# A change to a kernel

A Trainium2 kernel in Tile. Each change is traced through the code before it is run; then its result is given, and at the end why.

## The inputs

From the reference program:

~~~python
kernel_name = 'mk_sandwich_d1_jaxref_r4_e464f4'
def setup_inputs(seed: int=0):
    np.random.seed(seed)
    _w = jnp.asarray
    def _L0_attn_setup():
        import jax, jax.numpy as jnp
        import numpy as np
        EPS = 1e-06
        N_HEADS = 16
        def _stable_softmax(x):
            x_max = jax.lax.stop_gradient(jnp.max(x, axis=-1, keepdims=True))
            exp_x = jnp.exp(jnp.clip(x - x_max, -50.0, 50.0))
            return exp_x / (jnp.sum(exp_x, axis=-1, keepdims=True) + EPS)
        key = jax.random.key(seed)
        k1, k2, k3 = jax.random.split(key, 3)
        B, S, D = (2, 512, 256)
        x = jax.random.normal(k1, (B, S, D), dtype=jnp.float32)
        Wqkv = jax.random.normal(k2, (3 * D, D), dtype=jnp.float32) * 0.02
        Wout = jax.random.normal(k3, (D, D), dtype=jnp.float32) * (0.02 / np.sqrt(2))
        return {'x': x, 'Wqkv': Wqkv, 'Wout': Wout}
    _L0_attn_in = _L0_attn_setup()
    def _L0_ffn_setup():
        import jax, jax.numpy as jnp
        import numpy as np
        D_IN, D_HID = (256, 1024)
        def _ternary(key, shape):
            return jax.random.randint(key, shape, -1, 2).astype(jnp.float32)
        def _tlin(x, w, s):
            return jnp.einsum('bsi,oi->bso', x, w) * s
        key = jax.random.key(seed)
        ks = jax.random.split(key, 12)
        inv = lambda fan: 1.0 / np.sqrt(fan).astype(np.float32)
        return {'x': jax.random.normal(ks[0], (4, 512, D_IN), dtype=jnp.float32), 'w1_w': _ternary(ks[1], (D_HID, D_IN)), 'w1_s': jax.random.uniform(ks[2], (D_HID,), dtype=jnp.float32) * inv(D_IN), 'w2_w': _ternary(ks[3], (D_HID, D_IN)), 'w2_s': jax.random.uniform(ks[4], (D_HID,), dtype=jnp.float32) * inv(D_IN), 'h1_w': _ternary(ks[5], (D_HID, D_HID)), 'h1_s': jax.random.uniform(ks[6], (D_HID,), dtype=jnp.float32) * inv(D_HID), 'h2_w': _ternary(ks[7], (D_HID, D_HID)), 'h2_s': jax.random.uniform(ks[8], (D_HID,), dtype=jnp.float32) * inv(D_HID), 'w3_w': _ternary(ks[9], (D_IN, D_HID)), 'w3_s': jax.random.uniform(ks[10], (D_IN,), dtype=jnp.float32) * inv(D_HID)}
    _L0_ffn_in = _L0_ffn_setup()
    _d = {'L0_attn_x': _L0_attn_in['x'], 'L0_attn_Wqkv': _L0_attn_in['Wqkv'], 'L0_attn_Wout': _L0_attn_in['Wout'], 'L0_ffn_w1_w': _L0_ffn_in['w1_w'], 'L0_ffn_w1_s': _L0_ffn_in['w1_s'], 'L0_ffn_w2_w': _L0_ffn_in['w2_w'], 'L0_ffn_w2_s': _L0_ffn_in['w2_s'], 'L0_ffn_h1_w': _L0_ffn_in['h1_w'], 'L0_ffn_h1_s': _L0_ffn_in['h1_s'], 'L0_ffn_h2_w': _L0_ffn_in['h2_w'], 'L0_ffn_h2_s': _L0_ffn_in['h2_s'], 'L0_ffn_w3_w': _L0_ffn_in['w3_w'], 'L0_ffn_w3_s': _L0_ffn_in['w3_s']}
    _x0 = _d['L0_attn_x']
    _d['L0_attn_x'] = jax.random.normal(jax.random.fold_in(jax.random.key(seed), 1), (4, 1024, 256), dtype=_x0.dtype)
    del _x0
    return _d
~~~

## The kernel

This version passes the check below. Parts that the changes do not touch are left out, as marked.

~~~python
import math
from collections import deque
from contextlib import ExitStack
import concourse.bass as bass
import concourse.tile as tile
from concourse import mybir
from concourse.masks import make_identity
from concourse._compat import with_exitstack
F32 = mybir.dt.float32
F32R = mybir.dt.float32r
BF16 = mybir.dt.bfloat16
I32 = mybir.dt.int32
# ... lines 13 to 16 left out
P = 128
HEADS = 16
DH = 16
SLOT = 32
HPG = P // SLOT
NG = HEADS // HPG
# ... lines 23 to 35 left out
NQ = 512
WIDE = 1024
TPQ = NQ // P
SLOTS = 4
@with_exitstack
def tile_attention_ffn_block(ctx: ExitStack, tc: tile.TileContext, x, wqk, wv, wo, w1, w1s, w2, w2s, h1, h1s, h2, h2s, w3, w3s, out):
    nc = tc.nc
    B, S, D = x.shape
    bad = ctx.enter_context(tc.tile_pool(name="flag", bufs=1)).tile([1, 1], I32, name="bad")
    tile_fast(tc, x, wqk, wv, wo, w1, w1s, w2, w2s, h1, h1s, h2, h2s, w3, w3s, out, bad)
    failed = nc.values_load(bad[0:1, 0:1], min_val=0, max_val=1 << 24)
    with tc.If(failed > 0):
        tile_general(tc, x, wqk, wv, wo, w1, w1s, w2, w2s, h1, h1s, h2, h2s, w3, w3s, out)
class Step:
    def __init__(self, run, gap=0, tensor=True, heavy=False, work=0):
        self.run, self.gap, self.tensor, self.heavy, self.work = run, gap, tensor, heavy, work
# ... lines 52 to 81 stand in the diff
        rstd, nb = shifted
        self.nc.scalar.activation(o, t, AF.Identity, bias=nb[:, i : i + 1], scale=rstd[:, i : i + 1])
    def apply(self, o, t, stats, i):
        mv, rstd = stats
        self.nc.vector.tensor_scalar(o, t, mv[:, i, 0:1], rstd[:, i : i + 1], ALU.subtract, ALU.mult)
@with_exitstack
def tile_fast(ctx: ExitStack, tc: tile.TileContext, x, wqk, wv, wo, w1, w1s, w2, w2s, h1, h1s, h2, h2s, w3, w3s, out, bad):
    nc = tc.nc
    B, S, D = x.shape
    HID = w1.shape[1]
    DC = D // P
    HC = HID // P
    NT = S // P
    NH = S // NQ
    HPT = P // DH
    GPT = HPT // HPG
    const = ctx.enter_context(tc.tile_pool(name="const", bufs=1))
    xpool = ctx.enter_context(tc.tile_pool(name="x", bufs=1))
    small = ctx.enter_context(tc.tile_pool(name="small", bufs=3))
    dram = ctx.enter_context(tc.tile_pool(name="rounded", bufs=1, space=bass.MemoryType.DRAM))
    shuffle = ctx.enter_context(tc.tile_pool(name="shuffle", bufs=2, space=bass.MemoryType.DRAM))
    xs = [xpool.tile([P, NT, D], F32, tag=f"x{b}", name=f"x{b}") for b in range(B)]
    assert EARLY == NH * P
    def pieces(h, view):
        t, n = NH + (TPQ - 1) * h, TPQ * h
        return (slice(n, n + 1), view[:, h : h + 1, :]), (slice(n + 1, n + TPQ), view[:, t : t + TPQ - 1, :])
    def load_x(b, halves=range(NH)):
        view = x[b].rearrange("(t p) d -> p t d", p=P)
# ... lines 110 to 118 left out
    nc.scalar.activation(small.tile([P, 1], F32, tag="warm", name="warm", bufs=1), ones, AF.Exp)
    norms = Norms(nc, const, small)
    weights = {"w1": w1, "w2": w2, "w3": w3, "h1": h1, "h2": h2}
    rows_at_once = {n: WIDE // w.shape[1] for n, w in weights.items()}
    square = ("h1", "h2")
    blocks = [(n, c) for n, w in weights.items() if n not in square for c in range(0, w.shape[0] // P, rows_at_once[n])]
    corners = [(n, c, x) for n in square for c in range(HC // 2) for x in range(2)]
    counts = sum(w.shape[0] * w.shape[1] for w in weights.values()) // (P * WIDE)
    misses = const.tile([P, counts + B * 2], F32, name="misses")
# ... lines 128 to 133 left out
    both = ctx.enter_context(tc.tile_pool(name="both", bufs=1))
    ps = ctx.enter_context(tc.tile_pool(name="ps", bufs=3, space=PSUM))
    ps_acc = ctx.enter_context(tc.tile_pool(name="ps_acc", bufs=1, space=PSUM))
    ps_misc = ctx.enter_context(tc.tile_pool(name="ps_misc", bufs=1, space=PSUM))
    with ExitStack() as actx, ExitStack() as rctx:
# ... lines 139 to 155 left out
        def load_rest():
            def load(out, in_):
                return lambda: nc.sync.dma_start(out=out, in_=in_)
# ... lines 159 to 183 left out
        work = actx.enter_context(tc.tile_pool(name="work", bufs=2, side="right"))
        def misc(name):
            return ps_misc.tile([P, NQ], F32, tag="misc", name=name)
        def round_weights(n, c):
            st = {}
            def rows(w):
                return w[c * P : (c + rows_at_once[n]) * P, :].rearrange("(i p) d -> p i d", p=P)
            def load():
                st["w"] = work.tile([P, WIDE], F32, tag="w", name="w", bufs=1)
                nc.gpsimd.dma_start(out=st["w"].rearrange("p (i d) -> p i d", i=rows_at_once[n]), in_=rows(weights[n]))
            def cast():
                st["r"] = work.tile([P, WIDE], F32R, tag="wr", name="wr", bufs=1)
                nc.gpsimd.tensor_copy(st["r"], st["w"])
                nc.gpsimd.dma_start(out=rows(rounded[n]).bitcast(F32), in_=st["r"].bitcast(F32).rearrange("p (i d) -> p i d", i=rows_at_once[n]))
# ... lines 198 to 202 left out
            def load():
                st["w"] = work.tile([P, WIDE], F32, tag="w", name="w", bufs=1)
                rows = weights[n].rearrange("(j c p) (i x n) -> c x p j i n", j=2, p=P, i=2, x=2)[c, x]
                for j in range(2):
                    nc.gpsimd.dma_start(out=st["w"].rearrange("p (j i n) -> p j i n", j=2, i=2)[:, j], in_=rows[:, j])
            def store(r, k0, k1):
                nc.gpsimd.dma_start(
                    out=factors[n][k0:k1, :, c, x * half : (x + 1) * half].rearrange("k p n -> p k n").bitcast(F32),
                    in_=r.bitcast(F32).rearrange("p (k n) -> p k n", n=half)[:, : k1 - k0],
                )
# ... lines 213 to 231 left out
        def to_scalar(o, i, scale=1.0):
            nc.scalar.activation(o, i, AF.Copy, scale=scale)
        def to_vector(o, i, scale=1.0):
# ... lines 235 to 239 left out
            def gather(h, i):
                def run():
                    st["mv", h] = norms.gather(rows(h)[i : i + 2], i, st.get(("mv", h)))
                return run
            def root(h):
                def run():
                    st["ln", h] = norms.root(st["mv", h])
                return run
            def apply(h, i0):
                def run():
                    if i0 == 0:
                        st["xn"] = work.tile([P, TPQ, D], F32, tag="xn", name="xn", bufs=1)
                    for i in range(i0, i0 + 2):
                        norms.apply(st["xn"][:, i, :], rows(h)[i], st["ln", h], i)
                return run
            def transposes(h, c):
                def run():
                    if h == c == 0:
                        st["xT"] = work.tile([P, DC, S], F32, tag="xT", name=f"xT_{b}", bufs=1)
                    pt = space(f"pt_{b}_{h}_{c}")
                    for i in range(TPQ):
                        nc.tensor.transpose(pt[:, i * P : (i + 1) * P], st["xn"][:, i, c * P : (c + 1) * P], ident)
                    copy(st["xT"][:, c, h * NQ : (h + 1) * NQ], pt)
                return run
            def values(t0):
                def run():
                    pv = space(f"pv_{b}_{t0}").rearrange("p (t d) -> p t d", d=D)
                    for i in range(2):
                        for c in range(DC):
                            by_slots(pv[:, i, :], st["xT"][:, c, (t0 + i) * P : (t0 + i + 1) * P], wv_sb[:, c, :], start=c == 0, stop=c == DC - 1)
                    copy(cv[:, t0 : t0 + 2, :], pv)
# ... lines 271 to 283 left out
                def run():
                    sq = st["sq", w, m] = work.tile([P, NQ], BF16, tag="sq", name="sq", bufs=2)
                    hi = cq[w, m, "hi"][:, h * NQ : (h + 1) * NQ].bitcast(F32)
                    nc.vector.tensor_mul(sq, hi, hi)
# ... lines 288 to 292 left out
                        st["sum"] = work.tile([P, DC], F32, tag="sum", name="sum", bufs=2)
                        st["sum2"] = work.tile([P, DC], BF16, tag="sum2", name="sum2", bufs=2)
                    t = st["sum"][:, m : m + 1]
                    nc.vector.tensor_reduce(t, cq[1, m, "hi"].bitcast(F32), AX.X, ALU.add)
# ... lines 297 to 299 left out
                def run():
                    pn = space(f"pn_{b}_{m}_{h}")
                    for w in range(2):
                        nc.tensor.matmul(pn[SLOT * (2 * m + w) : SLOT * (2 * m + w + 1), :], heads_bf, st["sq", w, m], start=True, stop=True)
                    own = slice(2 * SLOT * m, 2 * SLOT * (m + 1))
                    nc.vector.tensor_reduce(st["norm"][own, TPQ * h : TPQ * (h + 1)], pn[own, :].rearrange("p (t n) -> p t n", n=P), AX.X, ALU.max)
# ... lines 306 to 343 left out
            def copy(u, j, n):
                def run(queue):
                    k = "hi" if (j // 2 == 0 if w == 0 else j % 2 == 0) else "lo"
                    r = (g % GPT) * HPG * DH + (2 * u + n) * DH
                    o = n * ROWS + j * DH
                    queue.dma_start(out=stacks[w, i, u][o : o + DH, c0:c1].bitcast(F32), in_=cq[w, m, k][r : r + DH, c0:c1].bitcast(F32))
                return run
# ... lines 351 to 355 left out
        def stack(b, g):
# ... lines 357 to 360 left out
            steps = few([lambda copy=copy: copy(nc.sync) for w in (1, 0) for copy in copies(g, w)], 4 if g < GPT or later["qk1"] == b else 6)
            steps[0].ready = lambda: g < GPT or later["qk1"] == b
            return steps + [Step(done, 0, False)]
        def slots(b, g, t0=0, t1=NT):
            def run():
                nc.gpsimd.tensor_copy(
                    vaug[g % 2][:, t0:t1, :, 0:DH], cv[:, t0:t1, HPG * DH * g : HPG * DH * (g + 1)].rearrange("p t (h e) -> p t h e", e=DH)
                )
                slotted[g % 2] = b, g, t1
            return run
        stacked, slotted, outstanding = [None] * 2, [None] * 2, []
        tiles = [(b, g, h, c, u) for b in range(B) for g in range(NG) for h in range(NH) for c in range(NT) for u in range(2)]
# ... lines 373 to 423 left out
        def divide_last(g, h, o, top):
            def run():
                both = ps.tile([P, 2, NQ], F32, tag="big", name="po")
# ... lines 427 to 434 left out
            return [Step(run, 1)]
        def ending(b, h, copy):
            st = {}
            def transposes(c):
                def run():
                    if c == 0:
                        st["oT"] = work.tile([P, DC, NQ], F32, tag="oT", name=f"oT_{b}_{h}", bufs=1)
                        st["y"] = (both if h else work).tile([P, TPQ, D], F32, tag="y", name=f"y_{b}_{h}", bufs=1)
# ... lines 443 to 445 left out
                    copy(st["oT"][:, c, :], pt)
                return run
            def project(t0):
                def run():
                    py = misc(f"py_{b}_{h}_{t0}").rearrange("p (t d) -> p t d", d=D)
                    for i in range(2):
                        for c in range(DC):
                            by_slots(py[:, i, :], st["oT"][:, c, (t0 + i) * P : (t0 + i + 1) * P], wo_sb[:, c, :], start=c == 0, stop=c == DC - 1)
                    (copy if b == B - 1 else to_scalar)(st["y"][:, t0 : t0 + 2, :], py)
                return run
            def gather(i):
                def run():
                    st["mv"] = norms.gather([st["y"][:, j, :] for j in range(i, i + 2)], i, st.get("mv"))
                return run
            def root():
# ... lines 461 to 468 stand in the diff
                    xr = xs[b][:, h * TPQ + i : h * TPQ + i + 2, :]
                    nc.vector.tensor_add(xr, xr, st["y"][:, i : i + 2, :])
                return run
            steps = [Step(transposes(c), 1, work=1) for c in range(DC)] + [Step(project(t), 2, heavy=True) for t in range(0, TPQ, 2)]
            tail = (
                [Step(gather(i), 1, False, work=1.6) for i in range(0, TPQ, 2)] + [Step(root, 0, False, work=0.3)]
                + [Step(apply(i), 1, False, work=1.2) for i in range(0, TPQ, 2)] + [Step(residual(i), 1, False, work=1) for i in range(0, TPQ, 2)]
            )
            if b < B - 1:
                return steps + [Step(lambda: side.add(tail), 0, False)]
            return steps + ([Step(open_ffn, 0, False)] if h == NH - 1 else []) + tail
        class Side:
            def __init__(self):
                self.first, self.rest, self.slot = [], [], 0
                self.room = 0.0
                self.tired = False
            def add(self, steps, first=False):
                chain = [list(steps), self.slot]
                (self.first if first else self.rest).append(chain)
                return chain
            def due(self, chain, slot, free):
                step = chain[0][0] if chain[0] else None
                if not step or slot - chain[1] < step.gap or step.tensor and not free:
                    return None
                return step if step.ready() and not (step.patient and self.tired) else None
            def next_tensor(self, slot):
                for steps, at in self.first + self.rest:
                    steps = list(steps)
                    while step := self.due((steps, at), slot, True):
                        if step.tensor:
                            return step
                        at = slot
                        steps.pop(0)
            def next_is_heavy(self):
                step = self.next_tensor(self.slot + 1)
                return step is not None and step.heavy
            def take(self, room=math.inf, spare=0.0):
                self.slot += 1
                free, heavy = True, False
                step = self.next_tensor(self.slot)
                self.room = min(self.room, 0.5) + room - (step.work - step.heavy if step else 0)
                for chain in self.first + self.rest:
                    while (step := self.due(chain, self.slot, free)) and (step.tensor or not step.work or self.room > spare):
# ... lines 512 to 514 left out
                        free = free and not step.tensor
# ... lines 516 to 518 left out
            def flush(self):
                while any(c[0] for c in self.first + self.rest):
                    self.take()
        side = Side()
# ... lines 523 to 528 left out
        def begin(b):
            if b + 1 < B:
# ... lines 531 to 537 left out
                steps = norm[0] + norm[1] + xt[0]
# ... lines 539 to 551 left out
        def unit_end(b, g, h):
# ... lines 553 to 557 left out
            if g == NG - 1:
                last = ending(b, h, to_scalar if (b, h) == (B - 1, NH - 1) else to_vector)
# ... lines 560 to 565 left out
            n, at = g + 2, b
            if n >= NG:
                n, at = n - NG, b + 1
# ... lines 569 to 580 left out
            elif g == NG - 3:
# ... lines 582 to 587 left out
                second[-DC].ready = lambda: not outstanding
                side.add([Step(lambda: None, 3, False)] + prepare(0, to_vector) + second)
            if g == NG - 1:
                begin(b + 1)
        spare = [cq[w, m, k] for m in range(DC) for w in range(2) for k in ("hi", "lo")]
# ... lines 593 to 595 left out
        halves_of = [(b, h) for b in range(B) for h in range(NH)]
        free = deque()
        ffn = {}
        order = (0, 1, 4, 5, 2, 3, 6)
# ... lines 600 to 602 left out
        def load_factor(q):
            if q >= B * 2 * len(order):
                return
            n, k = square[q // len(order) % 2], order[q % len(order)]
            for i, t in enumerate(ring_of[q % SLOTS]):
                nc.sync.dma_start(out=t.bitcast(F32), in_=factors[n][k, :, 2 * i : 2 * i + 2, :].bitcast(F32))
        def open_ffn():
            actx.close()
            fb = ctx.enter_context(tc.tile_pool(name="fb", bufs=1, side="right", reuse_waits="tile"))
            free.extend((fb, f"b{i}") for i in range(14))
            w3_sb = fb.tile([P, HC, D], F32R, name="w3_sb")
# ... lines 614 to 627 stand in the diff
            def rows():
                return [xs[b][:, t, :] for t in range(h * TPQ, (h + 1) * TPQ)]
            def apply(i0):
                def run():
                    if i0 == 0:
                        st["xn"] = both.tile([P, TPQ, D], F32, tag="y", name=f"fxn_{n}", bufs=1)
                        if b:
                            st["to"] = norms.shift(st["ln"])
                    for i in range(i0, i0 + 2):
                        (norms.scale if b else norms.apply)(st["xn"][:, i, :], rows()[i], st["to" if b else "ln"], i)
                return run
            def transposes(c):
                def run():
                    pt = misc(f"fpt_{n}_{c}")
                    for i in range(TPQ):
                        nc.tensor.transpose(pt[:, i * P : (i + 1) * P], st["xn"][:, i, c * P : (c + 1) * P], ident)
                    hi, lo = (t[:, c, :] for t in x_in[h])
# ... lines 645 to 654 stand in the diff
                self.t = self.at[0].tile([P, 2, NQ], dtype, tag=self.at[1], name=name, bufs=1)
            def release(self):
                free.append(self.at)
        class Operand:
            def __init__(self, raw, drop=()):
                self.raw, self.hi, self.lo, self.drop = raw, [None] * 2, [None] * 2, drop
            def high(self, i):
                self.hi[i] = Half("hi", F32R)
                nc.scalar.copy(self.hi[i].t, self.raw[i].t)
            def low(self, i):
                self.lo[i] = Half("lo", F32R)
                nc.vector.tensor_sub(self.lo[i].t, self.raw[i].t, self.hi[i].t.bitcast(F32))
                if self.drop:
                    self.raw[i].release()
            def pairs(self, c):
                return [half[c // 2].t[:, c % 2, :] for half in (self.hi, self.lo)]
            def release(self):
                for half in self.hi + self.lo:
                    half.release()
        def subtract(o, a, b):
            nc.vector.tensor_sub(o.t, a.t, b.t)
        def gated(x, steps):
            for h in range(NH):
                for m in range(HC):
                    i, c = m // (HC // 2), m % (HC // 2)
                    if c % 2 == 0:
                        x.setdefault((i, h), []).append(Half("g"))
# ... lines 682 to 693 left out
        class Layer:
            def __init__(self, x, corner, low):
                self.x = x
                self.b11, self.b21, self.b22, self.b12 = (x[at] for at in ((0, 0), (1, 0), (1, 1), (0, 1)))
                self.t2 = []
                self.moving = [corner, low] + [Operand(raw, True) for raw in (self.t2, self.b12, self.b21, self.b11, self.b22)]
                self.moving[2].drop = False
                self.out = {}
            def t1(self, i):
                return lambda: subtract(self.b11[i], self.b12[i], self.b11[i])
            def make2(self, i):
                def run():
                    self.t2.append(Half("t2"))
                    subtract(self.t2[i], self.b22[i], self.b11[i])
                return run
            def make4(self, i):
                def run():
                    subtract(self.b21[i], self.b21[i], self.t2[i])
                    self.t2[i].release()
                return run
            def make3(self, i):
                return lambda: subtract(self.b12[i], self.b22[i], self.b12[i])
            def high(self, k, i):
                return lambda: self.moving[k].high(i)
            def low(self, k, i):
# ... lines 719 to 738 stand in the diff
                        m = HC // 2 * i + 2 * r + j
                        nc.scalar.activation(o.t[:, j, :], (o.t if src is None else src)[:, j, :], AF.Gelu, scale=scale[:, m : m + 1])
                def space(r):
                    at[r] = ps.tile([P, 2, NQ], F32, tag="big", name="ph")
                    return at[r]
                def products(k, r, start):
                    p = at[r]
                    for c in range(HC // 2):
                        for j in range(2):
                            w = ring_of[(q + k) % SLOTS][c // 2][:, c % 2, (2 * r + j) * P : (2 * r + j + 1) * P]
                            for n, half in enumerate(self.moving[k].pairs(c)):
                                nc.tensor.matmul(
                                    p[:, j, :], w, half,
                                    start=start and c == n == 0, stop=c == HC // 2 - 1 and n == 1, skip_group_check=True,
                                )
                    if r:
                        self.moving[k].release()
                        load_factor(q + k + SLOTS)
                def add(n, i, j, r):
                    o = out[n][r]
                    out.setdefault((i, j), []).append(o)
                    nc.vector.tensor_add(o.t, at[r], o.t)
                    gelu(o, i, r)
                def keep_copy(n, r):
                    o = Half(n)
                    out.setdefault(n, []).append(o)
# ... lines 765 to 769 left out
                def branch(r):
                    first[r] = at[r]
                    nc.scalar.copy(space(r), first[r])
                first = {}
                def second(r):
                    p, at[r] = at[r], first[r]
                    products(1, r, False)
                    at[r] = p
                    straight(0, r, first[r])
                def after(g):
                    emit(steps.get(g, ()))
                    emit(extra.get(g, ()))
                space(0), products(0, 0, True), branch(0), after(0)
                space(1), products(0, 1, True), after(1)
                second(0), branch(1), after(2)
                products(2, 0, False), keep_copy("u", 0), after(3)
                second(1), after(4)
                products(2, 1, False), keep_copy("u", 1), after(5)
                for g in range(6, 14):
                    k, r = g // 2, g % 2
                    if k == 5:
                        space(r)
                    products(k, r, k == 5)
                    if k == 3:
                        keep_copy("w", r)
                    elif k == 4:
                        straight(1, r, at[r])
                    else:
# ... lines 798 to 842 stand in the diff
                    emit(after.get(2 * h + t0 // 2, ()))
                    if b == B - 1:
                        ln = norms.stats([z[:, t, :] for t in range(t0, t0 + 2)])
                        for j, t in enumerate(range(t0, t0 + 2)):
                            norms.apply(z[:, t, :], z[:, t, :], ln, j)
                            nc.vector.tensor_add(z[:, t, :], z[:, t, :], xs[b][:, h * TPQ + t, :])
                            for at, tokens in pieces(h, view):
# ... lines 850 to 883 stand in the diff
                st["total"] = small.tile([P, 1], F32, tag="total", name="total")
                nc.vector.tensor_reduce(st["total"], misses, AX.X, ALU.add)
            def run():
                pn = misc("pn")
                nc.tensor.matmul(pn[0:1, 0:1], st["total"], ones, start=True, stop=True)
                nc.vector.tensor_copy(bad, pn[0:1, 0:1])
            return [Step(add, 0, False), Step(run, 4)]
# ... lines 891 to 903 stand in the diff
                for at in ((0, 0), (1, 0), (0, 1), (1, 1)):
# ... lines 905 to 947 stand in the diff
            return ps.tile([P, 2, NQ], F32, tag="big", name=name)[:, 0, :] if alone else misc(name)
        def first_copy(*args):
            (to_scalar if alone else to_vector)(*args)
        norm, xt, qk, v, flags = prologue(0, first_space, first_copy)
        queues = [nc.scalar] + [nc.gpsimd, nc.sync] * 3 + [nc.gpsimd]
        idle = misc("idle")
        for _ in range(WARM):
            nc.tensor.matmul(idle, zeros[:, 0:P], zeros, start=True, stop=True)
        normalise = [steps[: TPQ // 2] for steps in xt]
        for step in norm[0] + normalise[0] + norm[1]:
            step.run()
        for h in range(NH):
            for step in xt[h][TPQ // 2 :]:
                step.run()
            for w, step in zip((1, 0), qk[0][h]):
                if (h, w) == (0, 0):
                    compact(0)
                step.run()
                for i, copy in enumerate(copies(0, w, h * NQ, (h + 1) * NQ)):
                    copy(queues[i % len(queues)])
                if w and h + 1 < NH:
                    for step in normalise[h + 1]:
                        step.run()
# ... lines 971 to 978 left out
        side.add([s for k in blocks for s in round_weights(*k)] + [s for k in corners for s in round_corners(*k)])
        made = seen = weighed = 0
        def make(end):
            nonlocal made
            for k in range(made, min(end, weighed + RING, len(tiles))):
                exponentials(k)
                made = k + 1
# ... lines 986 to 1020 left out
def tile_general(ctx: ExitStack, tc: tile.TileContext, x, wqk, wv, wo, w1, w1s, w2, w2s, h1, h1s, h2, h2s, w3, w3s, out):
    nc = tc.nc
    B, S, D = x.shape
    HID = w1.shape[1]
    DC = D // P
    HC = HID // P
    NT = S // P
    NH = S // NQ
    const = ctx.enter_context(tc.tile_pool(name="gconst", bufs=1))
    small = ctx.enter_context(tc.tile_pool(name="gsmall", bufs=3))
    work = ctx.enter_context(tc.tile_pool(name="gwork", bufs=2))
    one = ctx.enter_context(tc.tile_pool(name="gone", bufs=1))
    ps = ctx.enter_context(tc.tile_pool(name="gps", bufs=2, space=PSUM))
# ... lines 1034 to 1037 left out
    norms = Norms(nc, const, small)
    extra = ident.rearrange("p (i j) -> p i j", j=SLOT)[:, :, DH]
# ... lines 1040 to 1071 left out
        st = norms.stats(src)
# ... lines 1073 to 1081 left out
        st = norms.stats([y[:, i, :] for i in range(TPQ)])
# ... lines 1083 to 1189 left out
def kernel(**inputs):
# ... lines 1191 to 1194 left out
    B, S, D = a["attn_x"].shape
# ... lines 1196 to 1220 left out
~~~

## The check

Each version is built for the chip and then run in the instruction-level simulator with its race detector on. The run must end, and the outputs must be finite and agree with the reference within bounds. A version can fail by a data race, a semaphore race, a deadlock, NaN or inf, wrong values, a read of memory that it has not written, or a refusal by the build. The simulator fills memory that was never written with NaN and refuses most reads of bytes that still belong to an earlier tile. Tile gives a tile its slot at its first write; tiles of one tag take their slots in the order in which the code first writes them, while other ready work may be reordered; a deadlock over slots is found when the kernel is built.

## Change 1, to the kernel above

~~~diff
--- before.py
+++ after.py
@@ -52,30 +52,30 @@
         self.ready, self.patient = lambda: True, heavy
 class Norms:
     def __init__(self, nc, const, small):
-        self.nc, self.small = nc, small
+        self.nc, self.small, self.bufs = nc, small, 3
         self.minus_half = const.tile([P, TPQ], F32, name="minus_half")
         nc.vector.memset(self.minus_half, -0.5)
     def gather(self, tiles, i0=0, mv=None):
         nc = self.nc
         if mv is None:
-            mv = self.small.tile([P, TPQ, 2], F32, tag="mv", name="mv")
+            mv = self.small.tile([P, TPQ, 2], F32, tag="mv", name="mv", bufs=self.bufs)
         for i, t in enumerate(tiles):
-            st = self.small.tile([P, 6], F32, tag="st", name="st")
+            st = self.small.tile([P, 6], F32, tag="st", name="st", bufs=self.bufs)
             nc.vector.bn_stats(st, t)
             nc.vector.bn_aggr(mv[:, i0 + i, :], st)
         return mv
     def root(self, mv, n=TPQ):
         nc = self.nc
-        ve = self.small.tile([P, TPQ], F32, tag="ve", name="ve")
+        ve = self.small.tile([P, TPQ], F32, tag="ve", name="ve", bufs=self.bufs)
         nc.vector.tensor_scalar(ve[:, :n], mv[:, :n, 1], LN_EPS, None, ALU.add)
-        rstd = self.small.tile([P, TPQ], F32, tag="rstd", name="rstd")
+        rstd = self.small.tile([P, TPQ], F32, tag="rstd", name="rstd", bufs=self.bufs)
         nc.gpsimd.tensor_tensor(rstd[:, :n], ve[:, :n], self.minus_half[:, :n], ALU.pow)
         return mv, rstd
     def stats(self, tiles):
         return self.root(self.gather(tiles), len(tiles))
     def shift(self, stats, n=TPQ):
         mv, rstd = stats
-        nb = self.small.tile([P, TPQ], F32, tag="nb", name="nb")
+        nb = self.small.tile([P, TPQ], F32, tag="nb", name="nb", bufs=self.bufs)
         self.nc.vector.scalar_tensor_tensor(nb[:, :n], mv[:, :n, 0], -1.0, rstd[:, :n], ALU.mult, ALU.mult)
         return rstd, nb
     def scale(self, o, t, shifted, i):
@@ -461,8 +461,13 @@
                 st["ln"] = norms.root(st["mv"])
             def apply(i0):
                 def run():
+                    if b == B - 1 and i0 == 0:
+                        st["to"] = norms.shift(st["ln"])
                     for i in range(i0, i0 + 2):
-                        norms.apply(st["y"][:, i, :], st["y"][:, i, :], st["ln"], i)
+                        if b == B - 1:
+                            norms.scale(st["y"][:, i, :], st["y"][:, i, :], st["to"], i)
+                        else:
+                            norms.apply(st["y"][:, i, :], st["y"][:, i, :], st["ln"], i)
                 return run
             def residual(i):
                 def run():
@@ -614,14 +619,15 @@
             homes["w3"] = [w3_sb[:, c, :] for c in range(HC)]
             load_weights("w3")
             ffn["fb"] = fb
-        def norm_steps(tiles, st, gap=1):
+            norms.small, norms.bufs = fb, 6
+        def norm_steps(tiles, st):
             def gather(i):
                 def run():
                     st["mv"] = norms.gather(tiles()[i : i + 2], i, st.get("mv"))
                 return run
             def root():
                 st["ln"] = norms.root(st["mv"])
-            return [Step(gather(i), gap, False) for i in range(0, TPQ, 2)] + [Step(root, 0, False)]
+            return [Step(gather(i), 1, False) for i in range(0, TPQ, 2)] + [Step(root, 0, False)]
         def prepare(n, copy):
             st = {}
             b, h = halves_of[n]
@@ -645,10 +651,7 @@
                     copy(hi, pt)
                     nc.vector.tensor_sub(lo, pt, hi.bitcast(F32))
                 return run
-            return (
-                norm_steps(rows, st) + [Step(apply(i), 0 if b and i else 1, False) for i in range(0, TPQ, 2)]
-                + [Step(transposes(c), 1 if c or b else 2) for c in range(DC)]
-            )
+            return norm_steps(rows, st) + [Step(apply(i), 1, False) for i in range(0, TPQ, 2)] + [Step(transposes(c), 1 if c else 2) for c in range(DC)]
         class Half:
             def __init__(self, name, dtype=F32):
                 self.at = free.popleft()
@@ -719,20 +722,18 @@
                 return lambda: self.moving[k].low(i)
             def run(self, q, scale, extra):
                 out, at = self.out, {}
-                take = [side.take]
                 hi, lo = self.high, self.low
                 steps = {
                     0: [hi(2, 0), self.t1(1), self.make2(1), lo(2, 0)],
                     1: [hi(2, 1), lo(2, 1), self.make4(0), self.make4(1)],
                     2: [self.make3(0), self.make3(1), hi(3, 0), lo(3, 0)],
-                    3: [hi(3, 1), lo(3, 1)] + take,
-                    4: [hi(4, 0)] + take + [lo(4, 0)],
-                    5: [hi(4, 1)] + take + [lo(4, 1)],
-                    6: [hi(5, 0)] + take + [lo(5, 0)],
-                    7: [hi(5, 1)] + take + [lo(5, 1)],
-                    8: [hi(6, 0)] + take + [lo(6, 0)],
-                    9: [hi(6, 1)] + take + [lo(6, 1)],
-                    10: take, 11: take,
+                    3: [hi(3, 1), lo(3, 1)],
+                    4: [hi(4, 0), lo(4, 0)],
+                    5: [hi(4, 1), lo(4, 1)],
+                    6: [hi(5, 0), lo(5, 0)],
+                    7: [hi(5, 1), lo(5, 1)],
+                    8: [hi(6, 0), lo(6, 0)],
+                    9: [hi(6, 1), lo(6, 1)],
                 }
                 def gelu(o, i, r, src=None):
                     for j in range(2):
@@ -798,45 +799,43 @@
                         add(*(("w", 1, 1) if k == 5 else ("u", 0, 1)), r)
                     after(g)
                 return {n: out[n] for n in ((0, 0), (1, 0), (1, 1), (0, 1))}
-        def tail(b, h, z, gap):
-            st = {}
-            n = h * TPQ
+        class Tail:
+            def __init__(self, b, h, z):
+                self.b, self.n, self.h, self.z, self.mv = b, h * TPQ, h, z, None
+            def gather(self, i):
+                self.mv = norms.gather([self.z[:, t, :] for t in range(i, i + 2)], i, self.mv)
+            def root(self):
+                self.ln = norms.root(self.mv)
+            def apply(self, i0):
+                if i0 == 0:
+                    self.to = norms.shift(self.ln)
+                for t in range(i0, i0 + 2):
+                    norms.scale(self.z[:, t, :], self.z[:, t, :], self.to, t)
+            def add(self, t):
+                nc.vector.tensor_add(self.z[:, t : t + 2, :], self.z[:, t : t + 2, :], xs[self.b][:, self.n + t : self.n + t + 2, :])
+            def store(self):
+                for at, tokens in pieces(self.h, out[self.b].rearrange("(t p) d -> p t d", p=P)):
+                    nc.sync.dma_start(out=tokens, in_=self.z[:, at.start - self.n : at.stop - self.n, :])
+        def finish(b, x, after):
             view = out[b].rearrange("(t p) d -> p t d", p=P)
-            def apply(i0):
-                def run():
-                    if i0 == 0:
-                        st["to"] = norms.shift(st["ln"])
-                    for t in range(i0, i0 + 2):
-                        norms.scale(z[:, t, :], z[:, t, :], st["to"], t)
-                return run
-            def add(t):
-                def run():
-                    nc.vector.tensor_add(z[:, t : t + 2, :], z[:, t : t + 2, :], xs[b][:, n + t : n + t + 2, :])
-                return run
-            def store():
-                for at, tokens in pieces(h, view):
-                    nc.sync.dma_start(out=tokens, in_=z[:, at.start - n : at.stop - n, :])
-            return (
-                norm_steps(lambda: [z[:, t, :] for t in range(TPQ)], st, gap)
-                + [Step(apply(i), 0 if i else gap, False) for i in range(0, TPQ, 2)] + [Step(add(t), gap, False) for t in range(0, TPQ, 2)] + [Step(store, 0, False)]
-            )
-        def finish(b, x, after, then):
-            view = out[b].rearrange("(t p) d -> p t d", p=P)
+            tails = []
             for h in range(NH):
                 if h:
-                    block, z = None, both.tile([P, TPQ, D], F32, tag="y", name="z", bufs=1)
+                    z = both.tile([P, TPQ, D], F32, tag="y", name="z", bufs=1)
                 else:
                     block = Half("z")
                     z = block.t.rearrange("p c (t d) -> p (c t) d", d=D)
+                tails.append(Tail(b, h, z))
+                order = [c for i in ((1, 0) if h else (0, 1)) for c in range(i * HC // 2, (i + 1) * HC // 2)]
                 for t0 in range(0, TPQ, 2):
                     p = ps.tile([P, 2, NQ], F32, tag="big", name="pz")
-                    for c in range(HC):
+                    for c in order:
                         i, d = c // (HC // 2), c % (HC // 2)
                         for j in range(2):
                             for n, half in enumerate(x[i, h].pairs(d)):
                                 nc.tensor.matmul(
                                     p[:, j, :D], half[:, (t0 + j) * P : (t0 + j + 1) * P], homes["w3"][c],
-                                    start=c == n == 0, stop=c == HC - 1 and n == 1,
+                                    start=c == order[0] and n == 0, stop=c == order[-1] and n == 1,
                                 )
                     ts = slice(t0, t0 + 2)
                     nc.vector.tensor_mul(z[:, ts, :], p[:, :, :D], w3s_sb.unsqueeze(1).to_broadcast([P, 2, D]))
@@ -850,34 +849,46 @@
                                 k = h * TPQ + t - at.start
                                 if 0 <= k < at.stop - at.start:
                                     nc.sync.dma_start(out=tokens[:, k, :], in_=z[:, t, :])
+                        continue
+                    tails[h].gather(t0)
+                    if t0:
+                        tails[h].root()
+                    elif h:
+                        tails[0].apply(0)
+                        tails[0].apply(2)
                 for i in range(2):
                     x[i, h].release()
-                if b < B - 1 and not h:
-                    chain = side.add(tail(b, h, z, 2) + [Step(block.release, 0, False)], True)
-                elif b < B - 1:
-                    chain[0].extend([Step(lambda: None, 0, False)] + tail(b, h, z, 1) + then)
-                    return chain
-        def check_weights():
-            parts = []
-            for n, w in weights.items():
-                i = rows_at_once[n]
-                for c in range(0, w.shape[0] // P, i):
-                    parts.append(count(len(parts), w[c * P : (c + i) * P, :].rearrange("(i p) d -> p i d", p=P), i))
-            return parts
-        def count(k, rows, i):
-            st = {}
-            def load():
-                st["w"] = xs[0][:, TPQ * (k % 2) : TPQ * (k % 2 + 1), :].rearrange("p t d -> p (t d)")
-                nc.sync.dma_start(out=st["w"].rearrange("p (i d) -> p i d", i=i), in_=rows)
-            def cast():
-                st["i"] = ffn["fb"].tile([P, WIDE], mybir.dt.int8, tag="whole", name="whole", bufs=2)
-                nc.scalar.copy(st["i"], st["w"])
-            def run():
-                nc.vector.scalar_tensor_tensor(st["w"], st["w"], 1.0, st["i"], ALU.mult, ALU.not_equal, accum_out=misses[:, k : k + 1])
-            steps = [Step(load, 1, False), Step(cast, 2, False), Step(run, 2, False)]
-            for step in steps[1:]:
-                step.ready = lambda: quiet[0]
-            return steps
+            if b == B - 1:
+                return {}
+            one, two = tails
+            return {
+                0: [lambda: one.add(0)], 1: [lambda: one.add(2), one.store, block.release], 2: [lambda: two.apply(0)], 3: [lambda: two.apply(2)],
+                4: [lambda: two.add(0)], 5: [lambda: two.add(2), two.store],
+            }
+        class Checks:
+            def __init__(self):
+                self.blocks = [(w, c, rows_at_once[n]) for n, w in weights.items() for c in range(0, w.shape[0] // P, rows_at_once[n])]
+                self.loaded = self.made = self.seen = 0
+                self.st = {}
+            def load(self):
+                k = self.loaded
+                if k < min(len(self.blocks), self.seen + 2):
+                    w, c, i = self.blocks[k]
+                    self.st[k] = xs[0][:, TPQ * (k % 2) : TPQ * (k % 2 + 1), :].rearrange("p t d -> p (t d)")
+                    nc.sync.dma_start(out=self.st[k].rearrange("p (i d) -> p i d", i=i), in_=w[c * P : (c + i) * P, :].rearrange("(i p) d -> p i d", p=P))
+                    self.loaded += 1
+            def cast(self):
+                k = self.made
+                if k < self.loaded:
+                    self.st["i", k] = ffn["fb"].tile([P, WIDE], mybir.dt.int8, tag="whole", name="whole", bufs=2)
+                    nc.scalar.copy(self.st["i", k], self.st[k])
+                    self.made += 1
+            def run(self):
+                k = self.seen
+                if k < self.made:
+                    nc.vector.scalar_tensor_tensor(self.st[k], self.st[k], 1.0, self.st["i", k], ALU.mult, ALU.not_equal, accum_out=misses[:, k : k + 1])
+                    self.seen += 1
+                    self.load()
         def judge():
             st = {}
             def add():
@@ -891,13 +902,28 @@
         def until(done):
             while not done():
                 side.take()
-        quiet = [False]
         def feed_forward():
             chain = ends[B - 1, NH - 1]
-            checks = check_weights()
-            def check():
-                for k in range(2):
-                    side.add(sum(checks[k::2], []))
+            checks = Checks()
+            tails = {}
+            def split(o, i):
+                return [lambda: o.high(i), lambda: o.low(i)]
+            def ending(layer, drop):
+                for at in ((0, 0), (1, 0), (1, 1), (0, 1)):
+                    layer.out[at] = []
+                ops = {at: Operand(layer.out[at], drop) for at in ((0, 0), (1, 0), (1, 1), (0, 1))}
+                extra = {g: [] for g in range(14)}
+                for g, at, i in ((7, (0, 0), 0), (10, (0, 0), 1), (11, (1, 0), 0), (12, (1, 0), 1)):
+                    extra[g] += split(ops[at], i)
+                return ops, extra
+            def prepared(extra, steps):
+                for g, k in reversed(list(zip((3, 4, 4, 5, 6, 8, 9), range(7)))):
+                    extra[g].insert(0, steps[k].run)
+            def checked(steps, casts, runs):
+                for g in casts:
+                    steps[g].append(checks.cast)
+                for g in runs:
+                    steps[g].insert(0, checks.run)
             for b in range(B):
                 last = b == B - 1
                 x = {}
@@ -905,43 +931,50 @@
                     x[at] = []
                 corner, low = Operand(x[0, 0]), Operand(x[1, 0])
                 one = Layer(x, corner, low)
-                opened = [lambda: until(lambda: "fb" in ffn)] if b == 0 else []
-                def split(o, i):
-                    return [lambda: o.high(i), lambda: o.low(i)]
-                steps = {g: [side.take] for g in range(NH * HC)}
+                steps = {g: [] for g in range(NH * HC)}
+                if b == 0:
+                    for g in steps:
+                        steps[g].append(side.take)
+                    steps[7].append(lambda: until(lambda: "fb" in ffn))
+                for g, runs in tails.items():
+                    steps[g] += runs
                 for g, runs in (
-                    (7, opened + split(corner, 0)), (8, split(corner, 1)), (10, split(low, 0)), (11, split(low, 1)),
-                    (12, [one.t1(0)]), (13, [one.make2(0)]), (14, []), (15, []),
+                    (7 if b == 0 else 6, split(corner, 0)), (8 if b == 0 else 7, split(corner, 1)), (9, split(low, 0)), (11, split(low, 1)),
+                    (12, [one.t1(0)]), (14, [one.make2(0)]),
                 ):
                     steps[g] += runs
+                if b == 1:
+                    steps[6] += [checks.load, checks.load]
+                if b:
+                    checked(steps, (1, 6, 11), (3, 8, 13))
                 gated(x, steps)
                 until(lambda: made_factors[0] == len(corners) and "fb" in ffn)
-                if b + 1 < B:
-                    chain[0].extend(prepare(2 * b + 2, to_scalar) + prepare(2 * b + 3, to_scalar))
                 q = 2 * 7 * b
-                quiet[0] = True
-                ends_of = {}
-                def ending(layer, drop):
-                    for at in ((0, 0), (1, 0), (1, 1), (0, 1)):
-                        layer.out[at] = []
-                    ops = {at: Operand(layer.out[at], drop) for at in ((0, 0), (1, 0), (1, 1), (0, 1))}
-                    return ops, {
-                        8: split(ops[0, 0], 0), 9: split(ops[0, 0], 1), 10: split(ops[1, 0], 0), 11: split(ops[1, 0], 1),
-                    }
                 ops, extra = ending(one, False)
+                if b == 0:
+                    for g in range(3, 12):
+                        extra[g].append(side.take)
+                if b:
+                    checked(extra, (3, 4, 10), (5, 6, 12))
+                if not last:
+                    prepared(extra, prepare(2 * b + 2, to_scalar))
                 y = one.run(q, scales["h1"], extra)
+                until(lambda: not chain[0])
                 two = Layer(y, ops[0, 0], ops[1, 0])
                 ops, extra = ending(two, True)
-                extra[12] = split(ops[1, 1], 0) + split(ops[1, 1], 1)
+                if b:
+                    checked(extra, (3, 4), (5, 6))
+                if not last:
+                    prepared(extra, prepare(2 * b + 3, to_scalar))
+                else:
+                    for g, step in zip((8, 9), judge()):
+                        extra[g].append(step.run)
+                extra[12] += split(ops[1, 1], 0)
+                extra[13] += split(ops[1, 1], 1) + split(ops[0, 1], 0)
                 emit([two.t1(0), two.make2(0)])
                 two.run(q + 7, scales["h2"], extra)
-                until(lambda: not chain[0])
-                quiet[0] = False
-                if last:
-                    side.flush()
-                    side.add(judge())
-                    side.flush()
-                chain = finish(b, ops, {0: split(ops[0, 1], 0) + split(ops[0, 1], 1)}, [Step(check, 0, False)] if b == 0 else [])
+                tails = finish(b, ops, {0: split(ops[0, 1], 1)})
+            assert checks.seen == len(checks.blocks)
             side.flush()
         alone = True
         def first_space(name):
~~~

### Trace

1. Hunks in order.
 - `Norms` gains `self.bufs = 3`, passed for tags `mv`, `st`, `ve`, `rstd`, `nb`.
 - Attention `ending.apply` uses `shift` and `scale` when `b == B - 1`.
 - `open_ffn` sets `norms.small, norms.bufs = fb, 6`; `norm_steps` loses `gap`.
 - `prepare` has simpler gaps.
 - `Layer.run` loses its `side.take` calls.
 - `tail(...)` becomes class `Tail`; `finish` gets a chunk `order` and returns a dict.
 - `check_weights`/`count` become class `Checks` on `xs[0]`, tag `whole`, `misses`.
 - `feed_forward` places all this work at fixed group numbers.

2. Norms. In `tile_general` a fresh `Norms` still uses 3 buffers. After `open_ffn`, five tags of at most 32 bytes with 6 slots each add about 960 bytes to `fb`. The pool totals stand partly in omitted lines, so no sum can be formed; the growth is small. Live statistics: `finish` holds two sets (both tails), and `prepare` holds one at a time after the tails have ended. A seventh tile of a tag never precedes the last access of the first.

3. Ending for b=3. `shift` reads `mv[:, :4, 0]` and `rstd[:, :4]`. Both gathers and `root` come earlier in the chain, so all four columns exist. `st["to"]` is set when `i0 == 0`, before the second apply. The in-place ACT Identity on SBUF with [P,1] pointer operands is the form `Norms.scale` already has. If `root` ran with `small` and `shift` with `fb`, both pools are open.

4. Does fxn_2 meet a live y_3_1? Both use pool `both`, tag `y`, one slot. Formerly `prepare` was queued on the chain behind the ending; now it is emitted directly in `one.run`, while `until(lambda: not chain[0])` comes only afterwards. A first write of fxn_2 coded before a last access of y_3_1 could be a slot cycle. Count the takes: `steps[7]` holds `until(lambda: "fb" in ffn)`, so `open_ffn` has run by group 7, at slot s at the latest. The chain then needs s+1 gather 0, s+2 gather 2 and root (gap 0), s+3 and s+4 applies, s+5 and s+6 residuals. These are non-tensor steps, `ready` is true, and room is infinite with the default `take()`. Groups 8 to 15 give eight takes, so the tail ends by group 13. fxn_2 is first written at group 5 of `one.run`. That is later, and no cycle forms.

5. Tag `y` onwards. fxn_2 is last read by the transposes at groups 8 and 9 of layer one; fxn_3 is written at group 5 of layer two and read last at 9; `z` for h=1 comes in `finish`; its last access, `two.store`, is in gated group 5 of the next b. The next fxn is in the following `one.run`. Every first write follows the previous tile's last access in code.

6. `prepared`. `prepare` returns 2 gathers, root, 2 applies, 2 transposes: 7, matching `range(7)` and the seven entries of `(3, 4, 4, 5, 6, 8, 9)`. Reversed insertion at 0 leaves steps 1 then 2 at group 4. `x_in[h]` is rewritten in the layers, after `gated` of b has read it and before `gated` of b+1. For b=0, n=2 reads `xs[1]`, whose residuals were long since made.

7. Split positions need raw halves present. In `run`, (0,0) gets index 0 before `after(2)` and index 1 before `after(4)`; splits at 7 and 10. (1,0) is made at 8 and 9; splits at 11 and 12. (1,1) is made at 10 and 11; splits at 12 and 13. (0,1) index 0 is added at g=12; its split is at 13. Index 1 comes at 13, and its split is in `finish` after h=0, t0=0. In `gated`, (0,0) raw halves are complete after group 3, (1,0) after 7; for b≥1 `corner` at 6 and 7, `low` at 9 and 11. `t1(0)` at 12 needs `b12[0]`, from groups 8 and 9. `make2(0)` at 14 needs `b22[0]`, from 12 and 13, and `b11[0]` after `t1`. The one open point is whether group 13 is complete at 14: it is.

8. Does `free` run dry? Layer one starts with 8 raw, 4+4 operand halves and one t2: 17. If `straight`, whose body is omitted, takes one Half, then after group 3 there are 20, with a transient 21. At group 7: 14 after a release, `w` 15, moving 16, the new split 18. Group 8: straight 19, transient 21, then 20. Group 9: 16, 17, then 18. Group 10: 20. Group 11: 16 then 18. Group 12: 20. The old placement (8, 9, 10, 11) reached 22 at group 10. The peak falls by one if `straight` takes one Half. Layer two drops raws and sits lower from group 7. `finish` holds 15, the block, then 17 with a transient of 18.

9. `finish`. h=0 order is 0..7; h=1 order is 4..7, 0..3. `start` is at `order[0]`, n=0, and `stop` at `order[-1]`, n=1, for each j. Each j occupies its own 2 KiB bank (512 fp32), so one group's start does not clear the other's bits; the Trainium skill's PSUM page gives the zero region as the bank times the written quadrants. `order` is local, so `load_factor` keeps its own. `x[0,1]` index 1 is split before h=1 reads it, and releases follow the last matmul.

10. Tails. Gathers for h=0 at t0=0 and 2, then root; its applies run at h=1, t0=0. For h=1, gather 0, gather 2, root; applies in groups 2 and 3, adds at 4 and 5, store at 5. `block.release` follows `one.store`. `store` uses the kernel argument `out`, which resolves in `tile_fast`. For b=3 `continue` skips all of it after the inline stores.

11. Checks: blocks are 2+2+2+8+8 = 22, equal to `counts`. `xs[0]` is last read by `two.add(2)` at group 5 of b=1; the loads stand at group 6. b=1: group 1 and 3 do nothing; group 6 loads 0 and 1 and casts 0; 8 runs 0 and loads 2; 11 and 13 handle 1. Layer one handles 2, 3, 4; layer two 5, 6: 7 seen. b=2 gives 3+3+2 = 8, so 15. b=3: gated 18, layer one 21, layer two group 5 gives 22; the run at 6 is empty. `made - seen` never exceeds 2, which fits `bufs=2`. A load of block k+2 reuses the half just read by run k, in code order.

12. `judge` sits at groups 8 and 9 of b=3's second layer, after group 5's last `misses` write. A fp32 [P,1] matmul into misc and a vector copy to `bad` are unchanged. The assertion `checks.seen == 22` holds.

13. Removed takes: for b≥1 nothing is added to `side` any more, since tails, prepares, checks and judge are all called directly. The final `flush` covers leftovers. `quiet` and the `gap` argument have no printed user left; omitted lines cannot be inspected for others.

14. Weighing: no fault was found. The riskiest new access is the fxn_2 write into the single `y` slot, closed by the takes in groups 8 to 15 after the `until` in `steps[7]`. Residual risks are the unseen space total and `free` capacity. The forecast is a pass.

Verdict before the run: it passes the check (chance of passing: 85 in 100).

### Result

The version passed the check. It also gave the right result on a Trainium2 chip.

## Why change 1 passed

A near version read memory that it had not written, or went out of bounds:

~~~text
RuntimeError: Attempt to read data for sbuf tensor mv_7188 (id: 532) accessed memory that's potentially conflicting with
  - mv_6427 (line 61, id: 449)
~~~

From that version to this one:

~~~diff
--- before.py
+++ after.py
@@ -53,5 +53,5 @@
 class Norms:
     def __init__(self, nc, const, small):
-        self.nc, self.small = nc, small
+        self.nc, self.small, self.bufs = nc, small, 3
         self.minus_half = const.tile([P, TPQ], F32, name="minus_half")
         nc.vector.memset(self.minus_half, -0.5)
@@ -59,7 +59,7 @@
         nc = self.nc
         if mv is None:
-            mv = self.small.tile([P, TPQ, 2], F32, tag="mv", name="mv")
+            mv = self.small.tile([P, TPQ, 2], F32, tag="mv", name="mv", bufs=self.bufs)
         for i, t in enumerate(tiles):
-            st = self.small.tile([P, 6], F32, tag="st", name="st")
+            st = self.small.tile([P, 6], F32, tag="st", name="st", bufs=self.bufs)
             nc.vector.bn_stats(st, t)
             nc.vector.bn_aggr(mv[:, i0 + i, :], st)
@@ -67,7 +67,7 @@
     def root(self, mv, n=TPQ):
         nc = self.nc
-        ve = self.small.tile([P, TPQ], F32, tag="ve", name="ve")
+        ve = self.small.tile([P, TPQ], F32, tag="ve", name="ve", bufs=self.bufs)
         nc.vector.tensor_scalar(ve[:, :n], mv[:, :n, 1], LN_EPS, None, ALU.add)
-        rstd = self.small.tile([P, TPQ], F32, tag="rstd", name="rstd")
+        rstd = self.small.tile([P, TPQ], F32, tag="rstd", name="rstd", bufs=self.bufs)
         nc.gpsimd.tensor_tensor(rstd[:, :n], ve[:, :n], self.minus_half[:, :n], ALU.pow)
         return mv, rstd
@@ -76,5 +76,5 @@
     def shift(self, stats, n=TPQ):
         mv, rstd = stats
-        nb = self.small.tile([P, TPQ], F32, tag="nb", name="nb")
+        nb = self.small.tile([P, TPQ], F32, tag="nb", name="nb", bufs=self.bufs)
         self.nc.vector.scalar_tensor_tensor(nb[:, :n], mv[:, :n, 0], -1.0, rstd[:, :n], ALU.mult, ALU.mult)
         return rstd, nb
@@ -620,4 +620,5 @@
             load_weights("w3")
             ffn["fb"] = fb
+            norms.small, norms.bufs = fb, 6
         def norm_steps(tiles, st):
             def gather(i):
@@ -655,5 +656,4 @@
             def __init__(self, name, dtype=F32):
                 self.at = free.popleft()
-                print("FREE", name, len(free))
                 self.t = self.at[0].tile([P, 2, NQ], dtype, tag=self.at[1], name=name, bufs=1)
             def release(self):
@@ -918,5 +918,5 @@
                 return ops, extra
             def prepared(extra, steps):
-                for g, k in zip((3, 4, 4, 5, 6, 8, 9), range(7)):
+                for g, k in reversed(list(zip((3, 4, 4, 5, 6, 8, 9), range(7)))):
                     extra[g].insert(0, steps[k].run)
             def checked(steps, casts, runs):
~~~

The passing version's `prepared` inserts each step at the front of its group with `extra[g].insert(0, steps[k].run)`, and `zip((3, 4, 4, 5, 6, 8, 9), range(7))` puts two steps, 1 and 2, in group 4. Step 1 is `gather(2)`, which writes columns 2 and 3 of `mv`; step 2 is `root`, which reads `mv[:, :n, 1]` with n = 4. The `reversed(list(...))` inserts step 2 first and step 1 in front of it, so group 4 runs gather, then root.

In the near version the pairs come forwards: step 1 goes in, then step 2 lands in front. There `root` is issued after only `gather(0)` and reads two columns that the new tile has not written. Tile orders accesses that exist in the code; no earlier write of those columns exists to wait for. The message fits: a read for `mv_7188` touches bytes still belonging to `mv_6427`, both of tag `mv`. It does not name the reading instruction; `root`'s `tensor_scalar` is likely. The rule comes from the check's statement that such a read is refused.

The move of the statistics to `fb` with six slots differs too, but more slots do not write missing columns. Six slots with forward insertion was not run.

The trace in hindsight. The forecast was right. Step 6 decided it: "Reversed insertion at 0 leaves steps 1 then 2 at group 4". It closed the order but did not follow the consequence of the other order, and step 14 ranked the `fxn_2` slot as riskiest instead.

The recounts agree: 22 check blocks, seen as 7, 15, 22; a peak of 21 halves against 22 before, if `straight` takes one; 17 in `finish` with a transient of 18.

Step 4 rests on the left-out part of `Side.take`, step 8 on the left-out body of `straight`, step 7 partly on the omitted part of `gated`. The pass settles the open doubts of step 14, the space total and the capacity of `free`, for this build.

To carry over. When scheduled steps are put into groups with `insert(0, ...)`, write out every group that receives two of them, and check that a partial writer such as `gather(2)` still comes before the reader of the whole tile.
